# A change to a kernel

A Trainium2 kernel in raw Bass. Each change is traced through the code before it is run; then its result is given, and at the end why.

## The inputs

The reference program's inputs, by name, type and shape:

~~~text
L0_attn_x: float32 [4, 1024, 256]
L0_attn_W_in: float32 [1024, 256]
L0_attn_conv_w: float32 [512, 1, 3]
L0_attn_conv_b: float32 [512]
L0_attn_W_xproj: float32 [96, 512]
L0_attn_W_dt: float32 [512, 64]
L0_attn_b_dt: float32 [512]
L0_attn_A_log: float32 [16]
L0_attn_D: float32 [512]
L0_attn_W_out: float32 [256, 512]
L0_ffn_router_w: float32 [8, 256]
L0_ffn_router_b: float32 [8]
L0_ffn_expert_w: float32 [8, 256, 256]
L0_ffn_expert_b: float32 [8, 256]
L1_attn_wq: float32 [256, 1024]
L1_attn_wk: float32 [256, 1024]
L1_attn_wv: float32 [256, 1024]
L1_attn_wo: float32 [1024, 256]
L1_attn_proj: float32 [64, 64]
L1_attn_w1: float32 [256, 1024]
L1_attn_b1: float32 [1024]
L1_attn_w2: float32 [1024, 256]
L1_attn_b2: float32 [256]
L1_attn_g1: float32 [256]
L1_attn_beta1: float32 [256]
L1_attn_g2: float32 [256]
L1_attn_beta2: float32 [256]
L1_ffn_wqkv: float32 [2, 256, 1536]
L1_ffn_q_scale: float32 [2, 64]
L1_ffn_k_scale: float32 [2, 64]
L1_ffn_wo: float32 [2, 512, 256]
L1_ffn_ln_g: float32 [2, 256]
L1_ffn_ln_b: float32 [2, 256]
L1_ffn_w1: float32 [2, 256, 1364]
L1_ffn_b1: float32 [2, 1364]
L1_ffn_w2: float32 [2, 682, 256]
L1_ffn_b2: float32 [2, 256]
~~~

## The kernel

This version passes the check below. Parts that the changes do not touch are left out, as marked.

~~~python
import concourse.bass as bass
from concourse import mybir
from contextlib import ExitStack
import numpy as np
FP32 = mybir.dt.float32
BF16 = mybir.dt.bfloat16
ALU = mybir.AluOpType
ACT = mybir.ActivationFunctionType
AX = mybir.AxisListType
P = 128
B, L, D = 4, 1024, 256
T = B * L
KD = D // P
BLK = 512
TB = BLK // P
NBLK = T // BLK
NT = T // P
# ... lines 18 to 22 left out
H1, DH = 16, 64
FF1 = 1024
H2 = 8
INNER = H2 * DH
HID2 = int(D * 4 * 2 / 3)
MASKED = -1e30
class Turn:
    def __init__(self, pair, side):
        self.pair, self.side = pair, side
        self.i = pair * 2 + side
    def next(self):
        return Turn(self.pair, 1) if self.side == 0 else Turn(self.pair + 1, 0)
    def before(self):
        return Turn(self.pair, 0) if self.side else Turn(self.pair - 1, 1)
# ... lines 37 to 43 left out
    def __init__(self, sem, per=1, credit=0):
        self.sem, self.per, self.credit = sem, per, credit * per
    def at(self, i, k=None):
        return i * self.per + (self.credit + (self.per if k is None else k))
class Transfers:
    def __init__(self, sems, per=1, credit=0):
        self.sems, self.per, self.credit = sems, 16 * per, 16 * per * credit
    def at(self, turn, back=0):
        return turn.pair * self.per + (self.credit + self.per * (1 - back))
# ... lines 53 to 56 left out
        for sem in (c.sems if isinstance(c, Transfers) else [c.sem]):
# ... lines 58 to 67 left out
    def sb(self, name, shape, dt=FP32):
        return self.ctx.enter_context(self.nc.sbuf_tensor(f"{self.tag}_{name}", shape, dt))
# ... lines 70 to 74 left out
    def counter(self, name, per=1, credit=0):
        return Counter(self.sem(name), per, credit)
    def transfer(self, name, per=1, credit=0):
# ... lines 78 to 82 left out
    def sb(self, name, shape, dt=FP32):
        return self.memory.enter_context(self.nc.sbuf_tensor(f"{self.tag}_{name}", shape, dt))
def tiles_of(rows):
    return rows.rearrange("(t p) d -> p t d", p=P)
def block_rows(stream, turn, shift=0):
# ... lines 88 to 99 left out
def rstd_of(nc, pool, mv, rstd, eps, minus_half, n, mv_ready, eps_added, rstd_ready, i):
    pool.wait_ge(mv_ready.sem, mv_ready.at(i))
    nc.gpsimd.tensor_tensor(rstd[:, 0:n], mv[:, 0:n, 1], eps[:, 0:n], ALU.add).then_inc(eps_added.sem, 1)
    pool.wait_ge(eps_added.sem, eps_added.at(i))
    nc.gpsimd.tensor_tensor(rstd[:, 0:n], rstd[:, 0:n], minus_half[:, 0:n], ALU.pow).then_inc(rstd_ready.sem, 1)
# ... lines 105 to 109 left out
def ahead(eng, body, n=NT):
# ... lines 111 to 115 left out
def trailing(eng, body):
    for i in range(NT):
        body(Turn(i // 2, i % 2), i > 0, i < NT - 1, i < NT - 2)
def state_space_stage(nc, tag, w, src, dst, ident):
# ... lines 120 to 122 left out
    TX = TB + 1
    SLOTS = 3
    with ExitStack() as ctx:
# ... lines 126 to 133 left out
        minus_half, minus_one, eps = s.sb("minus_half", [P, TX]), s.sb("minus_one", [P, TX]), s.sb("eps", [P, TX])
# ... lines 135 to 158 left out
        consts = s.counter("consts")
# ... lines 160 to 162 left out
        sums_ready, mv_ready = s.counter("sums_ready", per=2), s.counter("mv_ready")
        eps_added, rstd_ready = s.counter("eps_added"), s.counter("rstd_ready")
        mean_turned, shift_ready = s.counter("mean_turned"), s.counter("shift_ready")
        h0_ready, res_ready = s.counter("h0_ready", credit=1), s.counter("res_ready", credit=1)
# ... lines 167 to 173 stand in the diff
        xd_made, xd_ready = s.counter("xd_made"), s.counter("xd_ready")
        bc_turned, bcT_ready = s.counter("bc_turned"), s.counter("bcT_ready")
        uT_made, uT_ready = s.counter("uT_made", per=TB), s.counter("uT_ready", per=TB)
# ... lines 177 to 196 left out
        def _(sp):
# ... lines 198 to 221 left out
            def store(k, half):
                sp.wait_ge(out_ready.sem, out_ready.at(k, half + 1))
                first = k * BLK + half * 2 * P
                sp.dma_start(tiles_of(dst[first:first + 2 * P, :]), out[:, half, :, :]).then_inc(out_sent.sems[half], 16)
# ... lines 226 to 235 left out
        def _(pool):
            give_credit(pool, res_ready, sums_odd)
            nc.gpsimd.memset(minus_half[:, :], -0.5)
            nc.gpsimd.memset(minus_one[:, :], -1.0)
            nc.gpsimd.memset(mv[:, :, :], 1.0)
            nc.gpsimd.memset(eps[:, :], EPS).then_inc(consts.sem, 1)
            pool.wait_ge(consts.sem, consts.at(0))
            def norm_factors(k):
                pool.wait_ge(mv_ready.sem, mv_ready.at(k))
                nc.gpsimd.tensor_tensor(rstd[:, :], mv[:, :, 1], eps[:, :], ALU.add).then_inc(eps_added.sem, 1)
                nc.gpsimd.tensor_tensor(shift[:, :], mv[:, :, 0], minus_one[:, :], ALU.mult).then_inc(mean_turned.sem, 1)
                pool.wait_ge(eps_added.sem, eps_added.at(k))
                nc.gpsimd.tensor_tensor(rstd[:, :], rstd[:, :], minus_half[:, :], ALU.pow).then_inc(rstd_ready.sem, 1)
# ... lines 249 to 251 left out
            def residual(k):
                pool.wait_ge(h0_ready.sem, h0_ready.at(k))
                nc.gpsimd.tensor_tensor(x[:, k % SLOTS, :, :], x[:, k % SLOTS, :, :], h0[:, :, :],
                                        ALU.add).then_inc(res_ready.sem, 1)
# ... lines 256 to 268 left out
            def add_odd(i, j):
# ... lines 270 to 274 left out
                nc.gpsimd.tensor_tensor(acc[:, k % 2, t, :], acc[:, k % 2, t, :], weighted[:, j, :], ALU.add)\
# ... lines 276 to 299 left out
        def _(act):
            give_credit(act, weighed)
            def copy_z(k, c):
                act.wait_ge(z_made.sem, z_made.at(k, c + 1))
# ... lines 304 to 311 stand in the diff
            def turn_u(k, t):
                act.wait_ge(uT_made.sem, uT_made.at(k, t + 1))
                nc.scalar.activation(uT[:, k % 2, t, :], pf[(t + 1) % 2][:, :], ACT.Copy).then_inc(uT_ready.sem, 1)
# ... lines 315 to 319 left out
            def hidden(k, d):
                act.wait_ge(tp_ready.sem, tp_ready.at(k, d + 1))
                nc.scalar.activation(hT[:, k % 2, d, 0:BLK], pf[d][:, :], ACT.Copy).then_inc(hT_ready.sem, 1)
            def hidden_after(k):
                act.wait_ge(after_tp.sem, after_tp.at(k // 2))
                nc.scalar.activation(hT[:, 0, :, BLK:BLK + 1], pf[0][:, 0:KD].unsqueeze(2), ACT.Copy).then_inc(after_hT.sem, 1)
            def u_after(k):
                act.wait_ge(after_made.sem, after_made.at(k // 2))
                nc.scalar.activation(u[:, :, BLK + 1:BLK + 2], pf[1][:, 0:CT].unsqueeze(2), ACT.Copy).then_inc(after_copied.sem, 1)
            def projected(k):
                act.wait_ge(xd_made.sem, xd_made.at(k))
                nc.scalar.activation(xd[:, :], pf[0][0:XR, :], ACT.Copy).then_inc(xd_ready.sem, 1)
            def bc_columns(k):
                act.wait_ge(bc_turned.sem, bc_turned.at(k))
                nc.scalar.activation(bcT[:, k % 2, :, :], pf[1][:, 0:TB * R].rearrange("p (t r) -> p t r", r=R),
                                     ACT.Copy).then_inc(bcT_ready.sem, 1)
# ... lines 336 to 376 left out
            def carry_over(i):
                act.wait_ge(state_ready.sem, state_ready.at(i))
                nc.scalar.activation(carry[:, i % NS, :].unsqueeze(2), state[:, i % 2, :, BLK - 1:BLK], ACT.Copy)\
                  .then_inc(carried, 1)
            def weigh(i, j):
# ... lines 382 to 384 left out
                nc.scalar.activation(weighted[:, j, :], pt[1][:, :], ACT.Copy,
# ... lines 386 to 395 left out
                last.then_inc(h0_ready.sem, 1)
            def rest_of_step(i):
                for k in range(N):
# ... lines 399 to 404 stand in the diff
                    elif r == -3:
                        act.wait_ge(abs_ready.sem, abs_ready.at(k))
                        nc.scalar.activation(work[:, :, :], work[:, :, :], ACT.Exp, scale=-1.0).then_inc(soft_steps.sem, 1)
# ... lines 408 to 413 left out
            for i in range(FIRST, END):
                if i == -15:
# ... lines 416 to 419 left out
                    nc.scalar.activation(decay[:, :], decay[:, :], ACT.Copy, scale=-1.0).then_inc(decay_ready.sem, 1)
# ... lines 421 to 440 left out
        def _(dve):
            give_credit(dve, h0_ready, out_ready, state_ready, sums_even, out_sent)
            dve.wait_ge(consts.sem, consts.at(0))
            def statistics(k):
# ... lines 445 to 456 left out
                for t in range(tiles):
                    part = slice(0, 1) if t == TB else slice(0, P)
                    last = nc.vector.bn_aggr(mv[part, t, :], sums[part, t, :])
# ... lines 460 to 467 stand in the diff
                dve.wait_ge(u_copied.sem, u_copied.at(k, c + 1))
                if c == 0:
# ... lines 470 to 475 stand in the diff
                    nc.vector.scalar_tensor_tensor(uc[:, c, :], u[:, c, tap:tap + BLK], conv_w[:, c, tap:tap + 1],
                                                   uc[:, c, :], ALU.mult, ALU.add).then_inc(conv_steps.sem, 1)
            def gate(k, c):
# ... lines 479 to 482 left out
            def output(k, half):
# ... lines 484 to 486 left out
                nc.vector.tensor_tensor(out[:, half, :, :], x[:, k % SLOTS, 2 * half:2 * half + 2, :],
                                        pf[half][:, :].rearrange("p (t d) -> p t d", d=D), ALU.add).then_inc(out_ready.sem, 1)
            def after_second_scan(i):
                for k in range(N):
# ... lines 491 to 497 left out
                    elif r == -1:
                        dve.wait_ge(soft_steps.sem, soft_steps.at(k))
                        dve.wait_ge(relu_ready.sem, relu_ready.at(k))
                        nc.vector.tensor_tensor(dt[:, k % 2, :, :], dt[:, k % 2, :, :], work[:, :, :],
                                                ALU.add).then_inc(dt_ready.sem, 1)
# ... lines 503 to 515 left out
            def scan(i, c):
# ... lines 517 to 527 left out
                nc.vector.tensor_tensor_scan(state[:, i % 2, c, :], da[:, i % 2, c, :], pu[c][:, :],
                                             carry[:, n, c:c + 1] if k % 2 else 0.0,
                                             ALU.mult, ALU.add).then_inc(state_ready.sem, 1)
            def add_even(i, j):
# ... lines 532 to 536 left out
                nc.vector.scalar_tensor_tensor(acc[:, k % 2, t, :], pt[0][:, :],
                                               bcT[:, k % 2, t, NS + i % NS:NS + i % NS + 1], acc[:, k % 2, t, :],
                                               ALU.mult, ALU.add).then_inc(sums_even.sem, 1)
# ... lines 540 to 554 left out
        def _(pe):
# ... lines 556 to 659 left out
            def product_out(k, half, t, part):
# ... lines 661 to 665 left out
                first = (2 * half + t) * P
                for c in (2 * part, 2 * part + 1):
                    last = nc.tensor.matmul(pf[half][:, t * D:(t + 1) * D], gatedT[:, c, first:first + P],
# ... lines 669 to 778 left out
def moe_stage(nc, tag, own, src, dst, ident, upcoming):
    with ExitStack() as ctx:
# ... lines 781 to 784 left out
        minus_half, eps = s.sb("minus_half", [P, TB]), s.sb("eps", [P, TB])
# ... lines 786 to 801 left out
        consts = s.counter("consts")
# ... lines 803 to 836 left out
        def _(pool):
            nc.gpsimd.memset(minus_half[:, :], -0.5)
            nc.gpsimd.memset(eps[:, :], EPS).then_inc(consts.sem, 1)
            pool.wait_ge(consts.sem, consts.at(0))
# ... lines 841 to 863 left out
        def _(dve):
# ... lines 865 to 895 left out
            def tile(turn, t):
# ... lines 897 to 900 left out
                nc.vector.tensor_tensor(acc, x[:, turn.side, t, :], bias[:, 0:D], ALU.add).then_inc(base_ready.sem, 1)
                dve.wait_ge(base_ready.sem, base_ready.at(turn.i, t + 1))
                for e in range(E):
                    if e % 2 == 0:
                        dve.wait_ge(ex_ready.sem, ex_ready.at(turn.i, t * PAIRS + e // 2 + 1))
                    nc.vector.scalar_tensor_tensor(
                        acc, ex[e // 2][:, e % 2 * D:(e % 2 + 1) * D], gate[:, turn.side, t, e:e + 1], acc,
                        ALU.mult, ALU.add).then_inc(sum_ready.sem, 1)
# ... lines 909 to 1009 left out
def linear_attention_stage(nc, tag, own, src, dst, ident, upcoming):
# ... lines 1011 to 1014 left out
    with ExitStack() as ctx:
# ... lines 1016 to 1020 left out
        minus_half, eps = s.sb("minus_half", [P, 1]), s.sb("eps", [P, 1])
# ... lines 1022 to 1031 left out
        den = s.sb("den", [P, H1])
# ... lines 1033 to 1042 left out
        consts = s.counter("consts")
# ... lines 1044 to 1049 left out
        proj_ready, exp_ready = s.counter("proj_ready", per=6), s.counter("exp_ready", per=4)
# ... lines 1051 to 1062 left out
        def _(sp):
# ... lines 1064 to 1068 left out
            for first in (Turn(0, 0), Turn(0, 1)):
                load(x[:, first.side, 0, :], rows(src, first), first, x_in.sems)
                load(keep[:, first.side, :], rows(own.w["keep"], first), first, keep_in.sems)
# ... lines 1072 to 1090 left out
            sp.wait_ge(y_ready.sem, y_ready.at(NT - 1))
            sp.dma_start(rows(dst, Turn(NT // 2 - 1, 1)), y[:, 1, :]).then_inc(y_out.sems[1], 16)
            for side in range(2):
                sp.wait_ge(y_out.sems[side], y_out.total(NT // 2))
        @block.gpsimd
        def _(pool):
# ... lines 1097 to 1100 left out
            nc.gpsimd.memset(eps[:, :], EPS).then_inc(consts.sem, 1)
            pool.wait_ge(consts.sem, consts.at(0))
            def front(turn):
                i = turn.i
                pool.wait_ge(mv_ready.sem, mv_ready.at(i))
                nc.gpsimd.tensor_tensor(rstd[:, :], mv[:, :, 1], eps[:, :], ALU.add).then_inc(eps_added.sem, 1)
                pool.wait_ge(eps_added.sem, eps_added.at(i, 1))
                nc.gpsimd.tensor_tensor(rstd[:, :], rstd[:, :], minus_half[:, :], ALU.pow).then_inc(rstd_ready.sem, 1)
# ... lines 1109 to 1113 left out
                nc.gpsimd.tensor_tensor(rstd2[:, :], rstd2[:, :], eps[:, :], ALU.add).then_inc(eps_added.sem, 1)
                pool.wait_ge(eps_added.sem, eps_added.at(i, 4))
                nc.gpsimd.tensor_tensor(rstd2[:, :], rstd2[:, :], minus_half[:, :], ALU.pow).then_inc(rstd2_ready.sem, 1)
# ... lines 1117 to 1123 left out
        def _(act):
            give_credit(act, v_ready)
            give_credit(act, attnT_ready)
            for f in range(4 * KD):
                j, g, k = f // (2 * KD), f // KD % 2, f % KD
                act.wait_ge(folded.sem, folded.at(0, f + 1))
                nc.scalar.activation(wqk[:, j, k, g * 512:(g + 1) * 512], pa[f % 2][:, :], ACT.Copy).then_inc(folded_read.sem, 1)
            def grow(turn):
                for g in range(4):
                    act.wait_ge(proj_ready.sem, proj_ready.at(turn.i, g + 1))
                    act.wait_ge(phi_ready.sem, phi_ready.at(turn.i if g >= 2 else turn.i - 1, g - 1 if g >= 2 else g + 3))
                    nc.scalar.activation(grown[:, g % 2, :], pa[g % 2][:, :], ACT.Exp).then_inc(exp_ready.sem, 1)
            def values(turn, g):
                act.wait_ge(proj_ready.sem, proj_ready.at(turn.i, 5 + g))
                heads = H1 // 2
                nc.scalar.activation(v[:, turn.side, g * heads:(g + 1) * heads, 0:DH],
                                                pa[g][:, :].rearrange("p (h d) -> p h d", d=DH), ACT.Copy).then_inc(v_ready.sem, 1)
            def body(turn, before, more, more2):
                act.wait_ge(h_ready.sem, h_ready.at(turn.i))
                act.wait_ge(y_ready.sem, y_ready.at(turn.i - 1))
                nc.scalar.activation(h_keep[:, :], h[:, turn.side, :], ACT.Copy).then_inc(kept.sem, 1)
# ... lines 1145 to 1153 left out
                for g in range(2):
                    act.wait_ge(at_ready.sem, at_ready.at(turn.i, g + 1))
                    nc.scalar.activation(
                        attnT[:, g * GP:(g + 1) * GP, :], pb[g][:, :].rearrange("p (r t) -> p r t", t=P), ACT.Copy).then_inc(attnT_ready.sem, 1)
                if more:
                    values(turn.next(), 1)
            act.wait_ge(consts.sem, consts.at(0))
# ... lines 1161 to 1165 left out
        def _(dve):
# ... lines 1167 to 1183 left out
            def features(turn):
                for g in range(4):
                    dve.wait_ge(exp_ready.sem, exp_ready.at(turn.i, g + 1))
                    nc.vector.tensor_scalar(grown[:, g % 2, :], grown[:, g % 2, :], 1.0, None, ALU.min).then_inc(min_ready.sem, 1)
                    dve.wait_ge(min_ready.sem, min_ready.at(turn.i, g + 1))
                    nc.vector.scalar_tensor_tensor(
                        qkT[:, turn.side, g // 2, g % 2 * GP:(g % 2 + 1) * GP, :],
                        pa[g % 2][:, :].rearrange("p (r t) -> p r t", t=P), 0.0,
                        grown[:, g % 2, :].rearrange("p (r t) -> p r t", t=P), ALU.max, ALU.add).then_inc(phi_ready.sem, 1)
            def residual(turn):
# ... lines 1194 to 1196 left out
                nc.vector.tensor_tensor(y[:, turn.side, :], h_keep[:, :], pt[:, 0:D], ALU.add).then_inc(y_ready.sem, 1)
            def body(turn, before, more, more2):
# ... lines 1199 to 1213 left out
                for c, (lo, hi) in enumerate(BANKS):
                    heads = 2 * (hi - lo)
                    bank = pc[c][:, 0:heads * VW].rearrange("p (h e) -> p h e", e=VW)
                    dve.wait_ge(num_ready.sem, num_ready.at(i, c + 1))
                    nc.vector.tensor_scalar(den[:, 2 * lo:2 * hi], bank[:, :, DH], 1e-6, None, ALU.add).then_inc(den_steps.sem, 1)
                    dve.wait_ge(den_steps.sem, den_steps.at(i, 2 * c + 1))
                    nc.vector.reciprocal(den[:, 2 * lo:2 * hi], den[:, 2 * lo:2 * hi]).then_inc(den_steps.sem, 1)
                    dve.wait_ge(den_steps.sem, den_steps.at(i, 2 * c + 2))
                    nc.vector.tensor_tensor(
                        attn[:, 2 * lo:2 * hi, :], bank[:, :, 0:DH],
                        den[:, 2 * lo:2 * hi].unsqueeze(2).to_broadcast([P, heads, DH]), ALU.mult).then_inc(attn_ready.sem, 1)
# ... lines 1225 to 1243 left out
            dve.wait_ge(consts.sem, consts.at(0))
# ... lines 1245 to 1253 left out
        def _(pe):
# ... lines 1255 to 1272 left out
            def queries_keys(turn):
                pe.wait_ge(hT_ready.sem, hT_ready.at(turn.i))
                for g in range(4):
# ... lines 1276 to 1284 left out
                    last.then_inc(proj_ready.sem, 1)
            def values(turn, g):
                pe.wait_ge(phi_ready.sem, phi_ready.at(turn.i, 3 + g))
                for k in range(KD):
                    last = nc.tensor.matmul(pa[g][:, :], hT[:, k, :], wv[:, k, g * 512:(g + 1) * 512],
                                            start=(k == 0), stop=(k == KD - 1))
                last.then_inc(proj_ready.sem, 1)
# ... lines 1292 to 1306 left out
            def body(turn, before, more, more2):
# ... lines 1308 to 1315 left out
                if more:
                    transposes(turn.next())
                scores_of(turn, 0)
                if more:
                    queries_keys(turn.next())
# ... lines 1321 to 1343 left out
                if more:
                    values(turn.next(), 0)
# ... lines 1346 to 1352 left out
                if more:
                    values(turn.next(), 1)
                    pe.wait_ge(hT_ready.sem, hT_ready.at(turn.next().i))
# ... lines 1356 to 1361 left out
            values(Turn(0, 0), 0)
            values(Turn(0, 0), 1)
# ... lines 1364 to 1394 left out
def ffn_stage(nc, tag, glu, own, src, shift_src, add_src, out_flat, out_padded, norm_out, ident, upcoming):
# ... lines 1396 to 1398 left out
    with ExitStack() as ctx:
# ... lines 1400 to 1402 left out
        minus_half, eps = s.sb("minus_half", [P, TB]), s.sb("eps", [P, TB])
        x = s.sb("x", [P, 2, TB, D])
        xs = s.sb("xs", [P, 2, TB, D]) if shift_src else x
        add = s.sb("add", [P, 2, TB, D]) if add_src is not None else None
# ... lines 1407 to 1419 left out
        consts = s.counter("consts")
# ... lines 1421 to 1441 left out
        def _(sp):
            def load(turn):
# ... lines 1444 to 1450 left out
                if add_src is not None:
                    sp.dma_start(add[:, turn.side, :, :], flat_rows(add_src, turn)).then_inc(x_in.sems[turn.side], 16)
# ... lines 1453 to 1479 left out
        def _(pool):
            nc.gpsimd.memset(minus_half[:, :], -0.5)
            nc.gpsimd.memset(eps[:, :], EPS).then_inc(consts.sem, 1)
            pool.wait_ge(consts.sem, consts.at(0))
            def front(turn):
                rstd_of(nc, pool, mv, rstd, eps, minus_half, TB, mv_ready, eps_added, rstd_ready, turn.i)
            def body(turn, more):
                if more:
                    front(turn.next())
# ... lines 1489 to 1491 left out
                first = nc.gpsimd.tensor_tensor(res[:, :, :], x[:, turn.side, :, :], b2_all, ALU.add)
                if add is None:
                    first.then_inc(res_ready.sem, 1)
                else:
                    first.then_inc(res_part.sem, 1)
                    pool.wait_ge(res_part.sem, res_part.at(turn.i))
                    nc.gpsimd.tensor_tensor(res[:, :, :], res[:, :, :], add[:, turn.side, :, :], ALU.add).then_inc(res_ready.sem, 1)
                if norm_out:
                    rstd_of(nc, pool, ymv, yrstd, eps, minus_half, TB, ymv_ready, yeps_added, yrstd_ready, turn.i)
# ... lines 1501 to 1528 left out
        def _(dve):
# ... lines 1530 to 1540 left out
            def hidden(turn):
                dve.wait_ge(tp_ready.sem, tp_ready.at(turn.i))
                for k in range(KD):
                    last = nc.vector.tensor_scalar(hT[:, k, :], tp[k][:, :], gain[:, k:k + 1], offset[:, k:k + 1],
                                                   ALU.mult, ALU.add)
                last.then_inc(hT_ready.sem, 1)
            def body(turn, more):
                if more:
                    front(turn.next())
                if glu:
                    for m, width in enumerate(widths):
# ... lines 1552 to 1554 left out
                        nc.vector.scalar_tensor_tensor(
                            act[0:width, m, :], up[2 * (m % 2)][0:width, :], b1[0:width, 0, m:m + 1],
                            gel[0:width, m % 2, :], ALU.add, ALU.mult).then_inc(act_ready.sem, 1)
                if more:
                    hidden(turn.next())
                dve.wait_ge(res_ready.sem, res_ready.at(turn.i))
                dve.wait_ge(y_out.sems[turn.side], y_out.at(turn, back=1))
                for t in range(TB):
                    dve.wait_ge(dn_ready.sem, dn_ready.at(turn.i, t + 1))
                    nc.vector.tensor_tensor(y[:, turn.side, t, :], res[:, t, :], dn[t % 2][:, 0:D], ALU.add).then_inc(y_ready.sem, 1)
# ... lines 1565 to 1575 left out
        def _(pe):
# ... lines 1577 to 1584 left out
            def body(turn, more):
# ... lines 1586 to 1605 left out
                if more:
                    transposes(turn.next())
# ... lines 1608 to 1630 left out
class WindowWeights(Weights):
    def __init__(self, nc, memory, tag, w, shared, first):
        super().__init__(nc, memory, tag)
        self.w, self.total, self.shared, self.first = w, 16 * 8, shared, first
        self.wqkv = self.sb("wqkv", [P, KD, 3 * INNER])
        self.wo = self.sb("wo", [P, H2 // 2, D])
        self.scales = self.sb("scales", [P, 4 * DH])
    def load(self, sp):
        w = self.w
        if self.first:
# ... lines 1641 to 1643 left out
        for at, vec in ((0, "q_scale"), (1, "k_scale")):
# ... lines 1645 to 1650 left out
def window_attention_stage(nc, tag, own, src, dst, ident, upcoming):
    PR = H2 // 2
    with ExitStack() as ctx:
        s = Scope(nc, ctx, tag)
# ... lines 1655 to 1661 stand in the diff
        squares = s.sb("squares", [P, 2, INNER])
        ss, rn = s.sb("ss", [P, 2, H2]), s.sb("rn", [P, 2, 2, H2])
        straight, turned = s.sb("straight", [P, 2, INNER]), s.sb("turned", [P, 2, INNER])
        rotated = s.sb("rotated", [P, 2, INNER])
# ... lines 1666 to 1668 left out
        v = s.sb("v", [P, 2, H2, DH])
        highest, nbias = s.sb("highest", [P, 2, 2, 2]), s.sb("nbias", [P, 2, 2, 2])
        probs = s.sb("probs", [P, H2, 2 * P])
        den, rden = s.sb("den", [P, H2]), s.sb("rden", [P, H2])
        probsT = s.sb("probsT", [P, H2, 2, P])
# ... lines 1674 to 1679 left out
        po = s.ps("po", [P, 512])
        pt = s.ps("pt", [P, 512])
        consts = s.counter("consts")
        x_in, res_in = s.transfer("x_in", per=3), s.transfer("res_in")
# ... lines 1684 to 1690 stand in the diff
        qkt_ready = s.counter("qkt_ready", per=2, credit=1)
        qT_ready, kT_ready = s.counter("qT_ready"), s.counter("kT_ready")
        st_ready, max_ready, nb_ready = s.counter("st_ready", per=4), s.counter("max_ready", per=4), s.counter("nb_ready", per=2)
        exp_ready = s.counter("exp_ready", per=8, credit=1)
        pt_ready = s.counter("pt_ready", per=4)
        p_even, p_odd = s.counter("p_even", per=2), s.counter("p_odd", per=2)
        ot_made, rden_ready, oT_ready = s.counter("ot_made"), s.counter("rden_ready"), s.counter("oT_ready", credit=1)
# ... lines 1698 to 1703 left out
        def _(sp):
            def row(turn):
                at = turn.i * P + turn.pair // (NT // 2 // B)
# ... lines 1707 to 1719 left out
            for first in (Turn(0, 0), Turn(0, 1)):
                start(first, load(first))
                start_residual(first)
            upcoming.load(sp)
            def body(turn, before, more, more2):
# ... lines 1725 to 1728 left out
                if before:
                    sp.wait_ge(y_ready.sem, y_ready.at(turn.i - 1))
                    store(turn.before())
                    if more:
                        start_residual(turn.next())
            trailing(sp, body)
            sp.wait_ge(y_ready.sem, y_ready.at(NT - 1))
            store(Turn(NT // 2 - 1, 1))
            for side in range(2):
                sp.wait_ge(y_out.sems[side], y_out.total(NT // 2))
        @block.gpsimd
        def _(pool):
# ... lines 1741 to 1747 stand in the diff
                nc.gpsimd.tensor_tensor(table[:, turn.side, :], raw[:, turn.side, :], scales[:, :],
                                                       ALU.mult).then_inc(table_ready.sem, 1)
            def rotation(turn):
                for j in range(2):
# ... lines 1752 to 1759 stand in the diff
                if more2:
                    front(Turn(turn.pair + 1, turn.side))
            pool.wait_ge(own.loaded, own.total)
# ... lines 1763 to 1767 left out
        def _(act):
            give_credit(act, hT_ready, sq_ready, v_ready, exp_ready, rows_ready)
            act.wait_ge(consts.sem, consts.at(0))
            def hidden(turn):
# ... lines 1772 to 1779 stand in the diff
                nc.scalar.activation(qT[:, :, :], pp[0][:, :].rearrange("p (r t) -> p r t", t=P), ACT.Copy).then_inc(qT_ready.sem, 1)
            def values(turn):
                act.wait_ge(proj_ready.sem, proj_ready.at(turn.i, 3))
                nc.scalar.activation(v[:, turn.side, :, :], pa[0][:, :].rearrange("p (h d) -> p h d", d=DH),
                                                ACT.Copy).then_inc(v_ready.sem, 1)
            def exps(turn, g, j):
                act.wait_ge(nb_ready.sem, nb_ready.at(turn.i, g + 1))
                for r in range(2):
                    head = 4 * g + 2 * r + j
                    nc.scalar.activation(
                        probs[:, head, :], sc[j][:, r, :], ACT.Exp, bias=nbias[:, g, j, r:r + 1],
                        scale=rn[:, turn.side, 0, head:head + 1], accum_out=den[:, head:head + 1]).then_inc(exp_ready.sem, 1)
            def columns(turn, g):
                act.wait_ge(pt_ready.sem, pt_ready.at(turn.i, 2 * g + 1))
                nc.scalar.activation(probsT[:, 4 * g:4 * g + 4:2, :, :],
                                               pp[0][:, :].rearrange("p (r s t) -> p r s t", r=2, t=P), ACT.Copy).then_inc(p_even.sem, 1)
            def widen(turn):
                act.wait_ge(rden_ready.sem, rden_ready.at(turn.i))
                nc.scalar.activation(wide[:, :].rearrange("p (h d) -> p h d", d=DH),
                                     rden[:, :].unsqueeze(2).to_broadcast([P, H2, DH]), ACT.Copy).then_inc(wide_ready.sem, 1)
            def reciprocal_rows(turn):
                act.wait_ge(spread_made.sem, spread_made.at(turn.i))
# ... lines 1802 to 1825 stand in the diff
            hidden(first)
            square(first, 0)
            square(first, 1)
# ... lines 1829 to 1842 stand in the diff
                def of_table(at, width):
                    return table[:, turn.side, at:at + width].unsqueeze(1).to_broadcast([P, H2, width])
                def heads(a):
                    return a.rearrange("p (h d) -> p h d", d=DH)
                nc.vector.tensor_tensor(heads(straight[:, j, :]), heads(pa[j][:, :]), of_table(j * DH, DH), ALU.mult)
                for a in range(2):
                    last = nc.vector.tensor_tensor(heads(turned[:, j, :])[:, :, a * half:(a + 1) * half],
# ... lines 1850 to 1860 stand in the diff
                nc.vector.tensor_tensor(
                    k_unit[:, :].rearrange("p (h d) -> p h d", d=DH),
                    rotated[:, 1, :].rearrange("p (h d) -> p h d", d=DH),
                    rn[:, turn.side, 1, :].unsqueeze(2).to_broadcast([P, H2, DH]), ALU.mult).then_inc(k_unit_ready.sem, 1)
            def maxima(turn, g):
                mask = masks[:, 2 if turn.side else 0 if turn.i % (L // P) == 0 else 1, :]
                for j in range(2):
                    dve.wait_ge(st_ready.sem, st_ready.at(turn.i, 2 * g + j + 1))
                    for r in range(2):
                        last = nc.vector.tensor_tensor_reduce(sc[j][:, r, :], sc[j][:, r, :], mask, 1.0, -3e38,
                                                              ALU.add, ALU.max, highest[:, g, j, r:r + 1])
                    last.then_inc(max_ready.sem, 1)
                dve.wait_ge(rn_ready.sem, rn_ready.at(turn.i))
                dve.wait_ge(max_ready.sem, max_ready.at(turn.i, 2 * g + 2))
                nc.vector.scalar_tensor_tensor(
                    nbias[:, g, :, :], highest[:, g, :, :], -1.0,
                    rn[:, turn.side, 0, 4 * g:4 * g + 4].rearrange("p (r j) -> p j r", j=2), ALU.mult, ALU.mult).then_inc(nb_ready.sem, 1)
# ... lines 1878 to 1884 left out
            def output(turn):
                dve.wait_ge(ot_made.sem, ot_made.at(turn.i))
# ... lines 1887 to 1889 left out
            def residual(turn):
                dve.wait_ge(out_ready.sem, out_ready.at(turn.i))
                dve.wait_ge(res_in.sems[turn.side], res_in.at(turn))
# ... lines 1893 to 1920 stand in the diff
            output(Turn(NT // 2 - 1, 1))
            residual(Turn(NT // 2 - 1, 1))
        @block.tensor
        def _(pe):
# ... lines 1925 to 1927 left out
            pe.wait_ge(consts.sem, consts.at(0))
# ... lines 1929 to 1935 left out
            def project(turn, g):
# ... lines 1937 to 1940 left out
                elif g == 1:
                    pe.wait_ge(rot_ready.sem, rot_ready.at(turn.i - 1, 2))
                    pe.wait_ge(sq_ready.sem, sq_ready.at(turn.i - 1, 2))
                else:
                    pe.wait_ge(rot_ready.sem, rot_ready.at(turn.i, 1))
                    pe.wait_ge(sq_ready.sem, sq_ready.at(turn.i, 1))
# ... lines 1947 to 1949 left out
                last.then_inc(proj_ready.sem, 1)
            def scores(turn, g):
# ... lines 1952 to 1955 left out
                for j in range(2):
                    if g == 0:
                        pe.wait_ge(exp_ready.sem, exp_ready.at(i - 1, 6 + 2 * j))
                    else:
                        pe.wait_ge(exp_ready.sem, exp_ready.at(i, 2 + 2 * j))
# ... lines 1961 to 1967 left out
            def columns(turn, g):
                i = turn.i
                for j in range(2):
                    pe.wait_ge(exp_ready.sem, exp_ready.at(i, 4 * g + 2 * j + 2))
# ... lines 1972 to 1997 left out
            def weighted(turn, g):
# ... lines 1999 to 2009 left out
                if g:
                    last.then_inc(ot_made.sem, 1)
# ... lines 2012 to 2026 left out
            def body(turn, before, more, more2):
                if more:
                    transposes(turn.next())
                scores(turn, 0)
                if before:
                    spread_reciprocals(turn.before(), True)
                if more:
                    project(turn.next(), 0)
                    project(turn.next(), 1)
                scores(turn, 1)
                columns(turn, 0)
                if more:
                    project(turn.next(), 2)
                if before:
                    output(turn.before(), turn.next() if more else None)
                columns(turn, 1)
                weighted(turn, 0)
                if more:
                    heads_to_rows(turn.next(), turn)
                weighted(turn, 1)
            first = Turn(0, 0)
            transposes(first)
            project(first, 0)
            project(first, 1)
            project(first, 2)
            heads_to_rows(first, None)
            trailing(pe, body)
            spread_reciprocals(Turn(NT // 2 - 1, 1), False)
            output(Turn(NT // 2 - 1, 1), None)
# ... lines 2056 to 2068 left out
def window_masks():
    t, j = np.arange(P)[:, None], np.arange(P)[None, :]
    own, before = np.where(j <= t, 0.0, MASKED), np.where(j >= t, 0.0, MASKED)
    none = np.full((P, P), MASKED)
    return np.concatenate([own, none, own, before, before, own], axis=1).astype(np.float32)
# ... lines 2074 to 2126 left out
def laid_out(inputs):
# ... lines 2128 to 2134 left out
    keep = np.ones((NT, P, 1), np.float32)
    keep[L // P - 1::L // P] = 0
    a.update(ident=np.eye(P, dtype=np.float32), rank=np.arange(E, 0, -1).astype(np.float32), causal=np.triu(np.ones((P, P), np.float32)),
             keep=keep.reshape(T, 1), tables=rotary_tables(), masks=window_masks())
# ... lines 2139 to 2150 left out
~~~

## The check

Each version is built for the chip and then run in the instruction-level simulator with its race detector on. The run must end, and the outputs must be finite and agree with the reference within bounds. A version can fail by a data race, a semaphore race, a deadlock, NaN or inf, wrong values, a read of memory that it has not written, or a refusal by the build. The simulator fills memory that was never written with NaN and refuses most reads of bytes that still belong to an earlier tile.

## Change 1, to the kernel above

~~~diff
--- before.py
+++ after.py
@@ -167,7 +167,7 @@
         tp_ready, hT_ready = s.counter("tp_ready", per=KD), s.counter("hT_ready", per=KD)
         after_tp, after_hT = s.counter("after_tp"), s.counter("after_hT")
         after_made, after_copied = s.counter("after_made"), s.counter("after_copied")
-        edge_ready = s.counter("edge_ready")
+        edge_ready, left_ready = s.counter("edge_ready"), s.counter("left_ready")
         u_made, u_copied = s.counter("u_made", per=CT), s.counter("u_copied", per=CT)
         z_made, z_copied, z_ready = s.counter("z_made", per=TB), s.counter("z_copied", per=TB), s.counter("z_ready")
         conv_steps, uc_ready = s.counter("conv_steps", per=2 * CT), s.counter("uc_ready")
@@ -304,8 +304,8 @@
                 nc.scalar.activation(z[:, c, :], pf[c % 2][:, :], ACT.Copy).then_inc(z_copied.sem, 1)
             def copy_u(k, c):
                 act.wait_ge(u_made.sem, u_made.at(k, c + 1))
-                if c == 0:
-                    act.wait_ge(edge_ready.sem, edge_ready.at(k))
+                if c == 0 and k % 2:
+                    act.wait_ge(left_ready.sem, left_ready.at(k // 2))
                 nc.scalar.activation(uc[:, c, :], pf[c % 2][:, :], ACT.Identity, bias=conv_b[:, c:c + 1],
                                      scale=conv_w[:, c, 1:2])
                 nc.scalar.activation(u[:, c, 1:BLK + 1], pf[c % 2][:, :], ACT.Copy).then_inc(u_copied.sem, 1)
@@ -399,6 +399,8 @@
                     r = i - k * NS
                     if r == -17:
                         normalised(k)
+                    elif r == -13 and k % 2:
+                        nc.scalar.activation(u[:, :, 0:1], u[:, :, BLK:BLK + 1], ACT.Copy).then_inc(left_ready.sem, 1)
                     elif r == -8:
                         act.wait_ge(conv_steps.sem, conv_steps.at(k))
                         nc.scalar.activation(uc[:, :, :], uc[:, :, :], ACT.Silu).then_inc(uc_ready.sem, 1)
@@ -460,8 +462,7 @@
                 last.then_inc(mv_ready.sem, 1)
             def edges(k):
                 if k % 2:
-                    nc.vector.memset(u[:, :, BLK + 1:BLK + 2], 0.0)
-                    nc.vector.tensor_copy(u[:, :, 0:1], u[:, :, BLK:BLK + 1]).then_inc(edge_ready.sem, 1)
+                    nc.vector.memset(u[:, :, BLK + 1:BLK + 2], 0.0).then_inc(edge_ready.sem, 1)
                 else:
                     nc.vector.memset(u[:, :, 0:1], 0.0).then_inc(edge_ready.sem, 1)
             def convolve(k, c):
@@ -470,6 +471,8 @@
                     dve.wait_ge(edge_ready.sem, edge_ready.at(k))
                     if k % 2 == 0:
                         dve.wait_ge(after_copied.sem, after_copied.at(k // 2))
+                    else:
+                        dve.wait_ge(left_ready.sem, left_ready.at(k // 2))
                 for tap in (0, 2):
                     if tap:
                         dve.wait_ge(conv_steps.sem, conv_steps.at(k, 2 * c + 1))
@@ -1655,7 +1658,7 @@
         s.adopt(own)
         wqkv, wo, scales = own.wqkv, own.wo, own.scales
         masks = own.shared.masks
-        minus_half = s.sb("minus_half", [P, H2])
+        minus_half, ss_kept = s.sb("minus_half", [P, 2, H2]), s.sb("ss_kept", [P, 2, H2])
         x, xs = s.sb("x", [P, 2, D]), s.sb("xs", [P, 2, D])
         raw, table = s.sb("raw", [P, 2, 4 * DH]), s.sb("table", [P, 2, 4 * DH])
         hT = s.sb("hT", [P, KD, P])
@@ -1684,7 +1687,8 @@
         table_ready = s.counter("table_ready")
         tp_ready, hT_ready = s.counter("tp_ready"), s.counter("hT_ready", credit=1)
         proj_ready, sq_ready = s.counter("proj_ready", per=3), s.counter("sq_ready", per=2, credit=1)
-        ss_steps, rn_ready = s.counter("ss_steps", per=4, credit=1), s.counter("rn_ready", per=2, credit=1)
+        ss_steps, rn_ready = s.counter("ss_steps", per=2, credit=1), s.counter("rn_ready", credit=1)
+        kept_ready = s.counter("kept_ready")
         rot_ready, sum_ready = s.counter("rot_ready", per=2, credit=1), s.counter("sum_ready", per=2, credit=1)
         k_unit_ready = s.counter("k_unit_ready")
         v_ready = s.counter("v_ready", credit=1)
@@ -1741,7 +1745,7 @@
             give_credit(pool, sum_ready, rn_ready)
             nc.gpsimd.memset(kT[:, :, :, :], 0.0)
             nc.gpsimd.memset(v[:, :, :, :], 0.0)
-            nc.gpsimd.memset(minus_half[:, :], -0.5).then_inc(consts.sem, 1)
+            nc.gpsimd.memset(minus_half[:, :, :], -0.5).then_inc(consts.sem, 1)
             pool.wait_ge(consts.sem, consts.at(0))
             def front(turn):
                 pool.wait_ge(x_in.sems[turn.side], x_in.at(turn))
@@ -1752,8 +1756,10 @@
                     pool.wait_ge(rot_ready.sem, rot_ready.at(turn.i, j + 1))
                     pool.wait_ge(qkt_ready.sem, qkt_ready.at(turn.i - 1, j + 1))
                     nc.gpsimd.tensor_tensor(rotated[:, j, :], straight[:, j, :], turned[:, j, :], ALU.add).then_inc(sum_ready.sem, 1)
-                    pool.wait_ge(ss_steps.sem, ss_steps.at(turn.i, 2 * j + 2))
-                    nc.gpsimd.tensor_tensor(rn[:, turn.side, j, :], ss[:, j, :], minus_half[:, :], ALU.pow).then_inc(rn_ready.sem, 1)
+                pool.wait_ge(ss_steps.sem, ss_steps.at(turn.i))
+                nc.gpsimd.tensor_scalar(ss_kept[:, :, :], ss[:, :, :], 1e-24, None, ALU.max).then_inc(kept_ready.sem, 1)
+                pool.wait_ge(kept_ready.sem, kept_ready.at(turn.i))
+                nc.gpsimd.tensor_tensor(rn[:, turn.side, :, :], ss_kept[:, :, :], minus_half[:, :, :], ALU.pow).then_inc(rn_ready.sem, 1)
             def body(turn, before, more, more2):
                 if more:
                     rotation(turn.next())
@@ -1772,8 +1778,8 @@
                 act.wait_ge(tp_ready.sem, tp_ready.at(turn.i))
                 nc.scalar.activation(hT[:, :, :], pt[:, 0:KD * P].rearrange("p (k t) -> p k t", t=P), ACT.Copy).then_inc(hT_ready.sem, 1)
             def square(turn, j):
-                act.wait_ge(proj_ready.sem, proj_ready.at(turn.i, j + 1))
-                act.wait_ge(ss_steps.sem, ss_steps.at(turn.i - 1, 2 * j + 1))
+                act.wait_ge(rot_ready.sem, rot_ready.at(turn.i, j + 1))
+                act.wait_ge(ss_steps.sem, ss_steps.at(turn.i - 1, j + 1))
                 nc.scalar.activation(squares[:, j, :], pa[j][:, :], ACT.Square).then_inc(sq_ready.sem, 1)
             def queries(turn):
                 act.wait_ge(qkt_ready.sem, qkt_ready.at(turn.i, 1))
@@ -1802,24 +1808,23 @@
                 nc.scalar.activation(rden_rows[:, :, :], pp[0][:, :].rearrange("p (r t) -> p r t", t=P),
                                      ACT.Copy).then_inc(rows_ready.sem, 1)
             def body(turn, before, more, more2):
+                if before:
+                    act.wait_ge(ot_made.sem, ot_made.at(turn.i - 1))
+                    values(turn)
                 if more:
                     hidden(turn.next())
                 if before:
-                    widen(turn.before())
-                    act.wait_ge(ot_made.sem, ot_made.at(turn.i - 1))
-                    values(turn)
+                    reciprocal_rows(turn.before())
                 exps(turn, 0, 0)
-                if before:
-                    reciprocal_rows(turn.before())
+                exps(turn, 0, 1)
                 if more:
                     square(turn.next(), 0)
-                exps(turn, 0, 1)
-                if more:
                     square(turn.next(), 1)
                 columns(turn, 0)
                 exps(turn, 1, 0)
                 exps(turn, 1, 1)
                 columns(turn, 1)
+                widen(turn)
                 if more:
                     queries(turn.next())
             first = Turn(0, 0)
@@ -1829,14 +1834,13 @@
             queries(first)
             values(first)
             trailing(act, body)
-            widen(Turn(NT // 2 - 1, 1))
             reciprocal_rows(Turn(NT // 2 - 1, 1))
         @block.vector
         def _(dve):
             give_credit(dve, ss_steps, rot_ready, oT_ready, y_ready, y_out)
             dve.wait_ge(consts.sem, consts.at(0))
             def rotate(turn, j):
-                dve.wait_ge(sq_ready.sem, sq_ready.at(turn.i, j + 1))
+                dve.wait_ge(proj_ready.sem, proj_ready.at(turn.i, j + 1))
                 dve.wait_ge(table_ready.sem, table_ready.at(turn.i))
                 dve.wait_ge(sum_ready.sem, sum_ready.at(turn.i - 1, j + 1))
                 half = DH // 2
@@ -1850,11 +1854,11 @@
                                                    heads(pa[j][:, :])[:, :, (1 - a) * half:(2 - a) * half],
                                                    of_table((2 + j) * DH + a * half, half), ALU.mult)
                 last.then_inc(rot_ready.sem, 1)
-                if j == 0:
-                    dve.wait_ge(rn_ready.sem, rn_ready.at(turn.i - 1))
-                nc.vector.tensor_reduce(ss[:, j, :], heads(squares[:, j, :]), AX.X, ALU.add).then_inc(ss_steps.sem, 1)
-                dve.wait_ge(ss_steps.sem, ss_steps.at(turn.i, 2 * j + 1))
-                nc.vector.tensor_scalar(ss[:, j, :], ss[:, j, :], 1e-24, None, ALU.max).then_inc(ss_steps.sem, 1)
+            def square_sums(turn, j):
+                dve.wait_ge(sq_ready.sem, sq_ready.at(turn.i, j + 1))
+                dve.wait_ge(rn_ready.sem, rn_ready.at(turn.i - 1))
+                nc.vector.tensor_reduce(ss[:, j, :], squares[:, j, :].rearrange("p (h d) -> p h d", d=DH),
+                                        AX.X, ALU.add).then_inc(ss_steps.sem, 1)
             def unit_keys(turn):
                 dve.wait_ge(rn_ready.sem, rn_ready.at(turn.i))
                 dve.wait_ge(sum_ready.sem, sum_ready.at(turn.i))
@@ -1893,28 +1897,31 @@
                 dve.wait_ge(y_out.sems[turn.side], y_out.at(turn, back=1))
                 nc.vector.tensor_tensor(y[:, turn.side, :], x[:, turn.side, :], pt[:, 0:D], ALU.add).then_inc(y_ready.sem, 1)
             def body(turn, before, more, more2):
-                i = turn.i
                 maxima(turn, 0)
-                if more:
-                    rotate(turn.next(), 0)
                 if before:
                     output(turn.before())
+                if more:
+                    rotate(turn.next(), 0)
+                    rotate(turn.next(), 1)
                 maxima(turn, 1)
                 if more:
-                    rotate(turn.next(), 1)
+                    square_sums(turn.next(), 0)
+                    square_sums(turn.next(), 1)
                 columns(turn, 0)
                 if before:
                     residual(turn.before())
+                dve.wait_ge(exp_ready.sem, exp_ready.at(turn.i))
+                nc.vector.reciprocal(rden[:, :], den[:, :]).then_inc(rden_ready.sem, 1)
+                if more:
+                    unit_keys(turn.next())
                 columns(turn, 1)
-                if more:
-                    unit_keys(turn.next())
-                dve.wait_ge(exp_ready.sem, exp_ready.at(i))
-                nc.vector.reciprocal(rden[:, :], den[:, :]).then_inc(rden_ready.sem, 1)
                 if more:
                     keys(turn.next())
             first = Turn(0, 0)
             rotate(first, 0)
             rotate(first, 1)
+            square_sums(first, 0)
+            square_sums(first, 1)
             unit_keys(first)
             keys(first)
             trailing(dve, body)
~~~

### Trace

1. Hunks in order.
 - A counter `left_ready` is added (per 1, no credit).
 - `copy_u` drops its `edge_ready` wait and waits `left_ready` for odd k.
 - A ScalarE copy `u[:, :, 0:1]` from `u[:, :, BLK:BLK + 1]` appears at r == -13, odd k.
 - `edges` loses the VectorE copy; its memset now increments `edge_ready`.
 - `convolve` waits `left_ready` for odd k.
 - Window stage: `minus_half` becomes [P, 2, H2] and `ss_kept` is new; `ss_steps` becomes per 2, `rn_ready` per 1, and `kept_ready` is new.
 - Pool's memset covers the new shape, and the clamp and pow run once on both halves.
 - `square` waits `rot_ready`; ScalarE's body is reordered and `widen(turn)` moves to its end.
 - `rotate` waits `proj_ready`; `square_sums` is split out, and VectorE's body and prologue are reordered.

2. Left copy, k = 1. It reads u column BLK=512, written by ScalarE's own `copy_u(0, c)`. Is that write complete? At r == -8 of block 0 ScalarE waited `conv_steps.at(0)`. VectorE's convolve had waited `u_copied.at(0, c + 1)` for each c before making those steps. Block k-1 reaches r = -8 at i = NS(k-1)-8, and the copy for k sits at NS·k-13, later for any NS above 5. The read follows completion.

3. The same wait closes the overwrite of column 0: both taps of `convolve(k-1)` are done. The memset of column 0 for even k-1 precedes them, by `edge_ready`. In reverse, the even memset of k+1 follows `convolve(k)` on VectorE, which waited `left_ready`. Nothing open on column 0.

4. Does dropping `edge_ready` from `copy_u` expose columns 1..512? Readers were `convolve(k-1)` and the old VectorE copy of column 512. The first is covered by `conv_steps`; the second is gone, replaced by ScalarE's own copy, which `copy_u` waits on. Column 513 is memset by VectorE for odd k; `u_after(k-1)` wrote it before, and `convolve(k-1)` waited `after_copied`. The later even `u_after` follows the odd block's conv steps, given its place near its own block.

5. Values: k=1 waits `left_ready.at(0)` = 1, k=3 waits 2, k=7 waits 4. There is one increment per odd k. ScalarE waits on its own queue here, so `copy_u(k, 0)` must be issued after r == -13. The call site of `copy_u` is among the left-out lines; the printed lines do not contradict the order.

6. Window counters. `ss_steps.at(i, j+1)` = 2i+2+(j+1), credit 2; VectorE adds two per turn. Turn 0: square waits `at(-1, 1)` = 1 and `at(-1, 2)` = 2, met by credit. `rn_ready.at(-1)` = 1 is met by credit; `at(0)` = 2 after one pow; turn 31 gives 33. `kept_ready.at(31)` = 32. All agree.

7. Pool operands. `ss`, `ss_kept`, `minus_half` and `rn[:, side, :, :]` are all [P, 2, 8] in SBUF, so Pool touches no PSUM. The clamp waits the full `ss_steps.at(i)`, and the pow waits `kept_ready`. The `minus_half` memset covers all 16 columns and is waited through `consts`. `square_sums(i+1)` waits `rn_ready.at(i)` before it overwrites `ss`, and the next clamp of `ss_kept` waits `ss_steps.at(i+1)`, so it follows the pow.

8. The `rn[:, side]` write for turn i against exps and maxima of i-2: `ss_steps(i)` comes from VectorE, which in body(i-2) waited `exp_ready.at(i-2)`. Old values have been consumed.

9. PSUM pa[j]. The Trainium skill's PSUM page says two engines on one bank and quadrant collide, reads included. VectorE `rotate` now reads first, after `proj_ready`; ScalarE `square` reads only after `rot_ready(i, j+1)`, whose increment is on the last multiply. That multiply comes last of three reads on VectorE's in-order queue. PE's g=1 and g=2 projections wait both `rot_ready` and `sq_ready`. Could `values(n)` on pa[0] overlap `rotate(n+1, 0)`? PE's g=0 wait line is left out, but the old `square(n+1,0)` could likewise only follow that projection, and its wait is untouched.

10. Prologue: PE projects 0 and 1; VectorE rotates 0 and 1; ScalarE squares 0 and 1; PE's third projection waits `rot_ready.at(0, 1)` and `sq_ready.at(0, 1)`; `square_sums` gives 4 on `ss_steps`, which is `at(0)`; Pool pows; `unit_keys` continues; heads_to_rows frees queries and keys. No cycle.

11. Middle turn n=5. ScalarE: values(5) after `ot_made(4)`, made at the end of PE body 4. hidden(6) needs transposes(6), first in PE's body. reciprocal_rows(4) needs spread(4), after scores(5, 0), needing `wide_ready(4)`, now given at the end of ScalarE's body 4. exps(5, 0, ·) needs maxima(5, 0), VectorE's first item. VectorE output(4) needs the rows just made. Rotates need projections 0 and 1, which need v(5) and hT(6), both done. Squares follow rotates.

12. VectorE maxima(5, 1) needs scores(5, 1), which need exps group 0; these precede the squares. square_sums(6) follows. ScalarE columns(5, 0) needs PE columns after scores(5, 1). PE project(6, 2) needs square 0. residual(4) needs PE output(4), next. The reciprocal needs all eight exps; exps(5, 1, ·) need only `nb_ready`, already given. unit_keys(6) needs Pool's pow, fed by square_sums. widen(5) needs the reciprocal. Then queries and keys follow PE heads_to_rows. No instruction waits on a later one of its own chain.

13. Moved buffers. `rden` overwritten at turn n: widen(n-1) read it, and wide → spread → rows → output(n-1) precedes the reciprocal. `den` overwritten by exps(n+1): ScalarE waited `rden_ready(n)` in widen(n). `wide` overwritten by widen(n): reciprocal_rows(n-1) waited `spread_made(n-1)`. `hT` overwritten by hidden(n+1): values(n) waited `proj_ready(n, 3)`, in the prologue for n=0. `v[n]`: protected by `ot_made(n-1)`. `k_unit`: keys(n) came before, after PE's transpose.

14. Last turn 31: `more` is false, and widen(31) still runs at the body's end; reciprocal_rows(31) follows spread(31) in PE's tail. VectorE output(31) and residual(31) come last. The removed tail widen is balanced, giving 32 increments.

15. SBUF growth is 96 bytes per partition, small. The riskiest access is the ScalarE copy into column 0 of `u`, closed by `act.wait_ge(conv_steps.sem, conv_steps.at(k))` of block k-1 and by `left_ready`. The remaining doubt is the unseen call site of `copy_u`. The forecast is a pass.

Verdict before the run: it passes the check (chance of passing: 83 in 100).

### Result

The version passed the check. It also gave the right result on a Trainium2 chip.

## Why change 1 passed

A near version failed with a data race:

~~~text
PsumBankConflict: PSUM bank conflict (core 0): DVE READ(win0_pa0) and the earlier Activation READ(win0_pa0) both use PSUM bank 0, partitions 0-31, and nothing orders them: the earlier instruction is Activation instruction #1332 and engine DVE is only synchronized with Activation instructions through #1331.
Prior Instruction I-24627 : ACT Activation wait:S[win0_ss_steps]>=1 out=[dt.float32@win0_squares_set:[[1024, 128], [1, 512]]] in=[dt.float32@win0_pa0_set:[[512, 128], [1, 512]], 0, 1, 0] func=ActivationFunctionType.Square  update:S[win0_sq_ready]++1
[cut]
~~~

From that version to this one:

~~~diff
--- before.py
+++ after.py
@@ -1779,5 +1779,5 @@
                 nc.scalar.activation(hT[:, :, :], pt[:, 0:KD * P].rearrange("p (k t) -> p k t", t=P), ACT.Copy).then_inc(hT_ready.sem, 1)
             def square(turn, j):
-                act.wait_ge(proj_ready.sem, proj_ready.at(turn.i, j + 1))
+                act.wait_ge(rot_ready.sem, rot_ready.at(turn.i, j + 1))
                 act.wait_ge(ss_steps.sem, ss_steps.at(turn.i - 1, j + 1))
                 nc.scalar.activation(squares[:, j, :], pa[j][:, :], ACT.Square).then_inc(sq_ready.sem, 1)
~~~

The place most easily broken is the shared read of `pa[j]`. Before, ScalarE squared first and `rotate` waited `sq_ready`. Now `rotate` waits `proj_ready`, `table_ready` and `sum_ready` before its three multiplies read `pa[j]`, and none of these orders it against the Square of the same turn and j, so the order has to come from the other side. `square` supplies it with `act.wait_ge(rot_ready.sem, rot_ready.at(turn.i, j + 1))`, and `last.then_inc(rot_ready.sem, 1)` stands on the last of those multiplies.

The near version kept `proj_ready.at(turn.i, j + 1)` in `square`. One increment then released both engines. Its message names DVE READ and Activation READ of `win0_pa0`, bank 0, partitions 0-31, with DVE synchronized only through Activation instruction #1331 while the Square is #1332. The printed `ss_steps` wait of 1 is `at(-1, 1)`, so it is the Square of turn 0, j = 0.

The rule comes from the message and from the Trainium skill's PSUM page: two engines on one bank and quadrant collide, two reads included. The only differing line is the wait. PE's later overwrites stay ordered because `project` for g = 1 and 2 waits both `rot_ready` and `sq_ready`. The simulator pass and the right result on a chip are separate evidence. The near version on a chip: not run.

The trace in hindsight. The forecast was right. Step 9 decided it: VectorE reads `pa[j]` first, and ScalarE's Square follows the `rot_ready` increment of the last multiply. Step 15 gave the top risk to column 0 of `u`; the near run shows that the `pa[j]` order, closed in step 9, is what one changed wait breaks. 

Step 5 (where `copy_u` is called), step 9 (PE's wait for g = 0), and parts of steps 4, 11 and 13 (`u_after` placement, the `wide_ready` and rows waits, `keys`) rested on left-out lines. The pass settles the step 5 doubt and shows that the reordered chain ends; it does not show the unprinted lines themselves.

To carry over. When a change reverses which of ScalarE and VectorE reads a PSUM bank first, check that what the engine now second waits for covers the first engine's last read, not only the matmul, since two reads of one bank and quadrant also collide.
